# A change to a kernel

A Trainium2 kernel in Tile. Each change is traced through the code before it is run; then its result is given, and at the end why.

## The inputs

From the reference program:

~~~python
kernel_name = 'mk_recurrent_d1_jaxref_r8_9c4b99'
~~~

The reference program's inputs, by name, type and shape:

~~~text
L0_attn_u: float32 [2, 1024, 512]
L0_attn_Lambda_ri: float32 [64, 2]
L0_attn_p_ri: float32 [64, 2]
L0_attn_q_ri: float32 [64, 2]
L0_attn_Vc_ri: float32 [64, 64, 2]
L0_attn_Ct_ri: float32 [1, 64, 2]
L0_attn_Bp: float32 [64, 1]
L0_attn_D: float32 [1]
L0_attn_log_step: float32 [1]
L0_ffn_w1: float32 [1376, 512]
L0_ffn_w3: float32 [1376, 512]
L0_ffn_w2: float32 [512, 1376]
L0_ffn_lora_A1: float32 [16, 512]
L0_ffn_lora_B1: float32 [1376, 16]
L0_ffn_lora_A3: float32 [16, 512]
L0_ffn_lora_B3: float32 [1376, 16]
L0_ffn_lora_A2: float32 [16, 1376]
L0_ffn_lora_B2: float32 [512, 16]
~~~

## The kernel

This version passes the check below. Parts that the changes do not touch are left out, as marked.

~~~python
import heapq
import itertools
import math
from collections import deque
from contextlib import ExitStack
import concourse.bass as bass
import concourse.tile as tile
from concourse import mybir
from concourse.masks import make_identity, make_upper_triangular
from concourse._compat import with_exitstack
F32 = mybir.dt.float32
I32 = mybir.dt.int32
AF = mybir.ActivationFunctionType
ALU = mybir.AluOpType
P = 128
DIM = 512
NDC = DIM // P
NST = 64
HID = 1376
NHC = (HID + P - 1) // P
R = 16
LORA_SCALE = 32.0 / 16.0
EPS = 1e-5
TB = 512
NTT = TB // P
NPAIR = NHC // 2
LAST = 2 * NPAIR
LASTR = HID - LAST * P
HALF = DIM // 2
JW = 2 * P
# ... lines 31 to 37 stand in the diff
    nc.vector.tensor_scalar(
        y.bitcast(I32), v.bitcast(I32), -0.5, float(0x5F3759DF), ALU.mult, ALU.add
    )
    for _ in range(3):
        nc.vector.tensor_tensor(t, y, y, ALU.mult)
        nc.vector.scalar_tensor_tensor(t, t, -0.5, v, ALU.mult, ALU.mult)
        nc.vector.scalar_tensor_tensor(y, t, 1.5, y, ALU.add, ALU.mult)
    return y
def exp_neg(nc, pool, x, times):
    magic = 1.5 * 2.0**23
    n = pool.tile([P, 1], F32, tag="ex_n", name="ex_n")
    nx = pool.tile([P, 1], F32, tag="ex_x", name="ex_x")
    r = pool.tile([P, 1], F32, tag="ex_r", name="ex_r")
    p = pool.tile([P, 1], F32, tag="ex_p", name="ex_p")
    two_n = pool.tile([P, 1], I32, tag="ex_2n", name="ex_2n")
    nc.vector.tensor_scalar(nx, x, -1.0, None, ALU.mult)
    yield
    nc.vector.tensor_scalar(n, nx, math.log2(math.e), magic, ALU.mult, ALU.add)
    yield
    nc.vector.tensor_scalar(n, n, magic, None, ALU.subtract)
    yield
    nc.vector.tensor_scalar(n, n, -126.0, 127.0, ALU.max, ALU.min)
    yield
    nc.vector.scalar_tensor_tensor(r, n, -0.693359375, nx, ALU.mult, ALU.add)
    yield
    nc.vector.scalar_tensor_tensor(r, n, 2.12194440e-4, r, ALU.mult, ALU.add)
    yield
    nc.vector.tensor_scalar(
        p, r, 1.0 / math.factorial(8), 1.0 / math.factorial(7), ALU.mult, ALU.add
    )
    yield
    for k in range(6, -1, -1):
        nc.vector.tensor_scalar(p, p, r, 1.0 / math.factorial(k), ALU.mult, ALU.add)
        yield
    nc.vector.tensor_scalar(two_n, n, 127.0, 2.0**23, ALU.add, ALU.mult)
    yield
    out = pool.tile([P, 1], F32, tag="ex_out", name="ex_out")
    nc.vector.scalar_tensor_tensor(
        out, p, times, two_n.bitcast(F32), ALU.mult, ALU.mult
    )
    yield
    return out
# ... lines 80 to 100 left out
):
    nc = tc.nc
    NB = x.shape[0] // TB
    NSB = NB // 2
    NJ = TB // JW
    et = mybir.EngineType
    ctx.enter_context(
        tc.manual_schedule(engines={et.PE, et.DVE, et.Activation, et.Pool})
    )
    add, sub, mult = ALU.add, ALU.subtract, ALU.mult
    const = ctx.enter_context(tc.tile_pool(name="const", bufs=1))
    dram = ctx.enter_context(
        tc.tile_pool(name="dram", bufs=1, space=bass.MemoryType.DRAM)
    )
    small = ctx.enter_context(tc.tile_pool(name="small", bufs=2))
# ... lines 116 to 129 stand in the diff
    xpool = ctx.enter_context(tc.tile_pool(name="xpool", bufs=1))
    wpool = ctx.enter_context(tc.tile_pool(name="wpool", bufs=2))
    xr = xpool.tile([P, 3, NSB, 2, TB], F32, name="xr")
    tin = ctx.enter_context(ExitStack())
    tinpool = tin.enter_context(tc.tile_pool(name="tinpool", bufs=1, side="right"))
    up = ctx.enter_context(ExitStack())
    upool = up.enter_context(tc.tile_pool(name="upool", bufs=1))
    xt = upool.tile([P, 4, NSB, 2, TB], F32, name="xt")
    t_in = {
        i: tinpool.tile([P, 7, TB], F32, name=f"t_in{i}") for i in (6, 7, 4)
    }
    b12 = [
        upool.tile([P, 2, TB], F32, tag=tag, name=f"b12_{sb}")
# ... lines 143 to 149 stand in the diff
    def after(delay, what):
        at(now[0] + delay, what)
    count = itertools.count()
    def load_x(b):
        room = (None, None, t_in[4], t_in[6])[b]
        tiles = []
        for tt in range(NTT):
            t = value() if room is None else room[:, tt, :]
            nc.sync.dma_start(out=t, in_=x[bass.ds(b * TB + tt * P, P), :])
            tiles.append(t)
# ... lines 160 to 164 left out
        for tt in tiles:
# ... lines 166 to 168 left out
    def norm_root(b):
# ... lines 170 to 174 left out
        nc.vector.scalar_tensor_tensor(shift, mv[:, :, 0], -1.0, rstd, mult, mult)
        norms[b] = (rstd, shift)
    def normalize(b):
        rstd, shift = norms[b]
        for tt, t in enumerate(x_in[b]):
            one = slice(tt, tt + 1)
            if tt % 2 == 0:
                nc.scalar.activation(
                    t, t, AF.Identity, bias=shift[:, one], scale=rstd[:, one]
                )
            else:
                nc.gpsimd.tensor_scalar(t, t, rstd[:, one], shift[:, one], mult, add)
# ... lines 187 to 193 stand in the diff
                    x_in[b][tt][:, dc * P : (dc + 1) * P],
                    ident,
                )
            at_ = slice(tt * P, (tt + 1) * P)
            halves = ps.rearrange("p (c k t) -> p c k t", c=2, k=2)
            if low == 0:
                nc.scalar.copy(xr[:, 0:2, sb, :, at_], halves)
            else:
                nc.scalar.copy(b12[sb][:, :, at_], halves[:, 0])
                nc.scalar.copy(xr[:, 2, sb, :, at_], halves[:, 1])
    def outer_token_sum(sb, name):
        b11, b21, b22 = (xr[:, i, sb] for i in range(3))
        t = [xt[:, i, sb] for i in range(4)]
        one, other = {
# ... lines 208 to 214 left out
        for sb in range(NSB):
            nc.sync.dma_start(out=b12_dram[:, sb], in_=b12[sb])
        nc.sync.dma_start(out=i12_dram, in_=xr[:, :, 1, 0, :])
    def inner_token_sum(name, raw):
        src, lo, n = (xr, 0, 3) if raw else (xt, 3, 4)
        to = {i: t[:, lo : lo + n, :] for i, t in t_in.items()}
        b11, b21, b12_, b22 = (src[:, :, s, k, :] for s in range(2) for k in range(2))
# ... lines 222 to 236 left out
    def load_lora(srcs, queue):
        lora["d"] = const.tile([P, DIM], F32, tag="lo_d", name="lo_d")
        lora["h"] = const.tile([P, LSPLIT], F32, tag="lo_h", name="lo_h")
        for half, (lo, hi) in enumerate(((0, LSPLIT), (LSPLIT, HID))):
            for i, (d, h) in enumerate(srcs):
                rows = slice(32 * (len(srcs) * half + i), 32 * (len(srcs) * half + i) + R)
                queue.dma_start(out=lora["d"][rows, :], in_=d)
                queue.dma_start(out=lora["h"][rows, : hi - lo], in_=h[:, lo:hi])
    def lora_factors(group, n, lo, width):
        half = int(lo >= LSPLIT)
        rows = slice(32 * (n * half + group), 32 * (n * half + group) + R)
        lo -= half * LSPLIT
        return lora["d"][rows, :], lora["h"][rows, lo : lo + width]
    def lora_product(ps, v, dc, lo, n, start=True):
        d, h = lora_factors(v, 2, lo, n)
        nc.tensor.matmul(
            ps,
            lhsT=d[:, dc * P : (dc + 1) * P],
            rhs=h,
            start=start,
            stop=True,
            skip_group_check=True,
        )
    def merge(to, ps):
        nc.vector.scalar_tensor_tensor(to, ps, LORA_SCALE, to, mult, add)
    def load_pair(c):
        w = wpool.tile([P, 8, 2, 2, P], F32, tag="w", name="w")
        for v, src in enumerate((w1T, w3T)):
            for half in range(2):
                slot = (1, 2, 0, 3)[2 * v + half]
                rows = src[half * HALF : (half + 1) * HALF, 2 * c * P : 2 * (c + 1) * P]
                nc.sync.dma_start(
                    out=w[:, slot].rearrange("p k m h -> p k (m h)"),
# ... lines 270 to 284 stand in the diff
        )
        sums = {1: (s1, a21, a22, add), 2: (s2, s1, a11, sub), 3: (s3, a11, a21, sub)}
        sums[4] = (s4_, a12, s2, sub)
        for name in names:
            nc.vector.tensor_tensor(*sums[name])
    def inner_weight_sum(w, s, name):
        a11, a12, a21, a22 = (w[:, 1:, k, m, :] for m in range(2) for k in range(2))
        j = {1: 5, 2: 6, 3: 7, 4: 3}[name]
        s[j] = upool.tile([P, 7, P], F32, tag=f"s{j}", name=f"s{j}")
        first, second, op = {
            1: (a21, a22, add),
            2: (s.get(5), a11, sub),
            3: (a11, a21, sub),
            4: (a12, s.get(6), sub),
# ... lines 299 to 307 left out
        both = const.tile([P, 2, 2 * NDC * LASTR], F32, tag="w2b", name="last")
# ... lines 309 to 312 left out
        for v, src in enumerate((w1T, w3T)):
# ... lines 314 to 317 left out
    def lora_last():
        ps = [bank("y"), bank("y")]
# ... lines 320 to 325 left out
    def merge_last(w, s, ps):
        for v in range(2):
            merge(w[:, v].rearrange("p c h -> p (c h)"), ps[v][:, : NDC * LASTR])
        a11, a12, a21, a22 = (w[:, v, 2 * k : 2 * k + 2] for v in range(2) for k in range(2))
# ... lines 330 to 333 left out
        return [a11, a12, a22, *(s[:, i] for i in range(4))]
    w2 = {}
    def load_w2():
        load_lora(((b2T, a2),), nc.sync)
        w2["a"] = wpool.tile([P, 8, DIM], F32, tag="w", name="w2_a")
        w2["b"] = const.tile([P, 3, DIM], F32, tag="w2b", name="w2_b")
# ... lines 340 to 342 left out
        nc.sync.dma_start(
            out=w2["b"][:, :2], in_=w2T[8 * P : LAST * P, :].rearrange("(c p) d -> p c d", p=P)
        )
        nc.sync.dma_start(out=w2["b"][:LASTR, 2], in_=w2T[LAST * P :, :])
    def w2_chunk(fc):
# ... lines 348 to 354 stand in the diff
            lhsT=h,
            rhs=d,
            start=True,
            stop=True,
# ... lines 359 to 366 stand in the diff
        vc = s4["vc"] = s4_tile([NST, 2, 2, NST], "vc")
        for half in range(2):
            nc.sync.dma_start(out=vc[:, :, half, :], in_=vcT)
        bp_sb = s4["bp"] = s4_tile([NST, 1], "bp_sb")
# ... lines 371 to 377 stand in the diff
        )
# ... lines 379 to 394 stand in the diff
        nc.vector.scalar_tensor_tensor(im, cos, lam_i, sq, mult, sub)
        yield
        nc.vector.tensor_scalar(re, cos, lam_r, -1.0, mult, mult)
        yield
        nc.vector.tensor_tensor(den, re, re, mult)
        yield
        nc.vector.tensor_tensor(sq, im, im, mult)
        yield
        nc.vector.tensor_tensor(den, den, sq, add)
        yield
        for n in range(NDC):
            nc.vector.reciprocal(den[:, n * P : (n + 1) * P], den[:, n * P : (n + 1) * P])
            yield
        res = den
        nc.vector.tensor_tensor(res[:NST, :], re[:NST, :], den[:NST, :], mult)
# ... lines 410 to 416 stand in the diff
                lhsT=s4["vc"][:, c, :, :].rearrange("m h n -> m (h n)"),
                rhs=s4["bp"],
                start=True,
                stop=True,
            )
# ... lines 422 to 428 stand in the diff
        v = s4_tile([P, 2, 2, 2], "v4")
        tmp = s4_tile([P, 2], "vtmp")
        for i in range(2):
            xr_, xi = par[:, 2 + 2 * i : 3 + 2 * i], par[:, 3 + 2 * i : 4 + 2 * i]
            nc.vector.tensor_scalar(tmp, y[:, 1, :], xi, None, mult)
            yield
            nc.vector.scalar_tensor_tensor(v[:, i, :, 0], y[:, 0, :], xr_, tmp, mult, add)
            yield
            nc.vector.tensor_scalar(tmp, y[:, 0, :], xi, None, mult)
            yield
            nc.vector.scalar_tensor_tensor(v[:, i, :, 1], y[:, 1, :], xr_, tmp, mult, sub)
            yield
        v4 = v.rearrange("p a b c -> p (a b) c")
        wv = s4_tile([P, 4, 2], "wv")
        nc.vector.tensor_copy(wv[:NST], v4[:NST])
        yield
        nc.vector.tensor_scalar(wv[NST:, :, 0], v4[NST:, :, 1], -1.0, None, mult)
        yield
        nc.vector.tensor_copy(wv[NST:, :, 1], v4[NST:, :, 0])
        yield
        s4["res"], s4["wv"] = res, wv
# ... lines 450 to 458 stand in the diff
                lhsT=s4["res"][:, lc * P : (lc + 1) * P],
                rhs=s4["wv"].rearrange("p v c -> p (v c)"),
                start=True,
                stop=True,
            )
# ... lines 464 to 470 stand in the diff
        def op(name, a, b, o):
            t = s4_tile([P, NDC], name)
            nc.vector.tensor_tensor(t, a, b, o)
            yield
            return t
        mul = mult
        dr = yield from op("dr", k11r, cos, mul)
        nc.vector.tensor_scalar(dr, dr, 1.0, None, add)
        yield
        di = yield from op("di", k11i, cos, mul)
        nr = yield from op("nr", k10r, cos, mul)
        ni = yield from op("ni", k10i, cos, mul)
        d2 = yield from op("d2", (yield from op("t0", dr, dr, mul)), (yield from op("t1", di, di, mul)), add)
        nc.vector.reciprocal(d2, d2)
        yield
        qr = yield from op("qr", (yield from op("t2", nr, dr, mul)), (yield from op("t3", ni, di, mul)), add)
        qi = yield from op("qi", (yield from op("t4", ni, dr, mul)), (yield from op("t5", nr, di, mul)), sub)
        nc.vector.tensor_tensor(qr, qr, d2, mul)
        yield
        nc.vector.tensor_tensor(qi, qi, d2, mul)
        yield
        mr = yield from op("mr", (yield from op("t6", k01r, qr, mul)), (yield from op("t7", k01i, qi, mul)), sub)
        mi = yield from op("mi", (yield from op("t8", k01r, qi, mul)), (yield from op("t9", k01i, qr, mul)), add)
        er = yield from op("er", k00r, mr, sub)
# ... lines 495 to 501 stand in the diff
            for i, (f, g, o) in enumerate(((a_i, a_r, add), (a_r, a_i, sub))):
                tz = s4_tile([P, P], "tz")
                nc.vector.tensor_scalar(tz, e_i, f, None, mul)
                yield
                nc.vector.scalar_tensor_tensor(z[i][:, lc, :], e_r, g, tz, mul, o)
                yield
        s4["z"] = z
        yield from pause(8)
# ... lines 510 to 516 stand in the diff
                e_r, e_i = edft[:, 0, lc, :], edft[:, 1, lc, :]
                z_r, z_i = zr[:, lc, :], zi[:, lc, :]
                for sign, z, e in (
                    ((0, z_r, e_r), (1, z_i, e_i)),
                    ((1, z_i, e_r), (1, z_r, e_i)),
                    ((1, z_r, e_r), (0, z_i, e_i)),
                    ((0, z_i, e_r), (0, z_r, e_i)),
                )[lc * t1 % 4]:
                    terms[sign].append((z, e))
            for sign, ps in enumerate((plus, minus)):
                for n, (z, e) in enumerate(terms[sign]):
                    nc.tensor.matmul(
                        ps[:, t1 * P : (t1 + 1) * P],
                        lhsT=z,
                        rhs=e,
                        start=n == 0,
                        stop=n == len(terms[sign]) - 1,
                    )
            yield
        yield from pause(3)
# ... lines 537 to 543 stand in the diff
        nc.vector.scalar_tensor_tensor(
            conv[:, :P], ident, s4["par"][:, 9:10], conv[:, :P], mult, add
        )
        yield
    def product(ps, pairs, first):
        for i, (lhsT, rhs) in enumerate(pairs):
            nc.tensor.matmul(
                ps,
                lhsT=lhsT,
                rhs=rhs,
                start=first and i == 0,
                stop=i == len(pairs) - 1,
                skip_group_check=True,
            )
    class Chain:
        def __init__(self, pairs, rows, keep, got):
            self.pairs, self.rows, self.keep, self.got = pairs, rows, keep, got
        def snapshot(self, o):
            t = self.keep(o)[: self.rows, :]
            nc.scalar.copy(t, self.x)
            return t
        def total(self, o, t):
            nc.vector.tensor_tensor(t, t, self.y, add)
            self.got(o, t)
        def step(self, i):
            rows = self.rows
# ... lines 570 to 576 stand in the diff
                self.w = bank("w")[:rows, :]
                nc.scalar.copy(self.w, self.x)
            elif i == 2:
                after(1.2, lambda: self.got(11, self.w))
            elif i == 6:
                self.s2 = self.snapshot(21)
            elif i == 5:
                s4_ = self.snapshot(22)
                after(2.1, lambda: self.total(22, s4_))
            elif i == 3:
                after(1.2, lambda: self.got(12, self.x))
            elif i == 4:
                after(1.2, lambda: self.total(21, self.s2))
    def store_g(g, rows, chunk, sb, low):
        nc.sync.dma_start(
            out=g_dram[sb * NJ : (sb + 1) * NJ, :rows, chunk, low, :].rearrange(
                "j p t -> p j t"
            ),
            in_=g.rearrange("p (j t) -> p j t", j=NJ),
        )
    class Gate:
        def __init__(self, rows, chunk, sb):
# ... lines 599 to 605 stand in the diff
        def silu(self, o, c, src):
            nc.scalar.activation(c, c if src is None else src, AF.Silu)
            self.c[o] = c
            self.pair_up()
        def pair_up(self):
            for low, (one, three) in enumerate(((11, 21), (12, 22))):
                if one in self.c and three in self.c:
                    g, act = self.c.pop(three), self.c.pop(one)
                    nc.gpsimd.tensor_tensor(g, act, g, mult)
                    store_g(g, self.rows, self.chunk, self.sb, low)
    def last_chain(ab, sb):
        a, gate = ab, Gate(LASTR, LAST, sb)
        def pairs(i):
            n = B_AT[i]
            b = xr[:, n, sb] if n < 3 else xt[:, n - 3, sb]
            return [(a[A_AT[i]][:, k, :], b[:, k, :]) for k in range(2)]
        def got(o, c):
            if o < 20:
                gate.put(o, value("c")[:LASTR, :], c)
            else:
                gate.put(o, c)
        return Chain(pairs, LASTR, lambda o: value(), got)
    def pair_chains(c, w, s, order):
        st = {}
        def at(name, o):
            key, n = (name + "_one", o - 11) if o < 20 else (name + "_three", o - 21)
            if key not in st:
                st[key] = upool.tile(
                    [P, 2, TB], F32, tag=key, name=key, bufs=2 if key == "ua_three" else 1
                )
            return st[key][:, n, :]
        def plus(o, to, a, b):
            (nc.vector if o < 20 else nc.gpsimd).tensor_tensor(to, a, b, add)
        def chain(j):
# ... lines 640 to 651 left out
            def got(o, m):
# ... lines 653 to 660 left out
                elif early3:
                    held = st["early3"][1]
                    held[o] = m
                    if o < 20:
                        held[o] = value("c")
                        nc.scalar.copy(held[o], m)
                else:
                    if j == 5:
                        plus(o, ua, ua, m)
                    t = value("c") if o < 20 else m
                    plus(o, t, ua if j in (2, 3) else at("u3", o), m)
                    gate.put(o, t)
                    if j == 5 and "early3" in st:
                        g3, held = st["early3"]
                        plus(o, held[o], held[o], ua)
# ... lines 676 to 683 stand in the diff
                lhsT=lhs[sc // 2][:, sb, sc % 2, tok],
                rhs=conv[:, : DIM - sc * P],
                start=(sc == 0),
                stop=(sc == NDC - 1),
            )
        return y
    def add_chain(n, ch, places=PLACES):
        made = []
        def step(i):
            if not made:
                made.append(ch())
            made[0].step(i)
        for i, p in places:
            at(7 * n + p, lambda i=i: step(i))
# ... lines 698 to 706 left out
    w_pair, s_pair = {0: load_pair(0)}, {c: {} for c in range(NPAIR)}
    x_in[2], x_in[3] = load_x(2), load_x(3)
    w_pair[1] = load_pair(1)
    for b in range(2):
        norm_stats(b, range(NTT))
        norm_root(b)
        normalize(b)
        if b == 0:
            ps_last = lora_last()
# ... lines 716 to 723 stand in the diff
                pairs_made[c] = pair_chains(c, w_pair[c], s_pair[c], orders[c])
            return pairs_made[c][n]
        return make
    pairs_made, orders = {}, {}
    for c in range(NPAIR):
# ... lines 729 to 744 stand in the diff
        at(18.6 + 0.3 * name, lambda name=name: outer_token_sum(1, name))
    at(20.1, spill)
    at(4.4, lambda: norm_stats(2, range(4)))
    at(5.4, lambda: norm_stats(3, range(2)))
    at(8.3, lambda: norm_stats(3, range(2, 4)))
    for b in (2, 3):
        at(8.5, lambda b=b: norm_root(b))
        at(9.5 + b, lambda b=b: normalize(b))
        for i in range(2):
            at(10.5 + 2 * b + i, lambda b=b, i=i: transpose(b, range(2 * i, 2 * i + 2)))
    for name, when in ((1, 12.7), (2, 13.7), (4, 14.7), (3, 33.3)):
        at(when, lambda name=name: inner_weight_sum(w_pair[0], s_pair[0], name))
    for name, raw, when in (
# ... lines 758 to 760 left out
        (2, False, 24.6),
        (4, True, 26.6),
        (4, False, 29.6),
        (1, True, 34.6),
# ... lines 765 to 801 stand in the diff
                (3, ready(7)),
                (1, ready(5)),
                (2, ready(5) + 1),
                (4, max(ready(3), ready(5) + 2)),
            ):
                at(
                    when,
                    lambda nx=nx, name=name: inner_weight_sum(w_pair[nx], s_pair[nx], name),
                )
        else:
# ... lines 812 to 844 stand in the diff
            ]
# ... lines 846 to 964 stand in the diff
    lp, lc, j = np.arange(P)[:, None], np.arange(NDC)[None, :], np.arange(P)
    l = 4 * lp + lc
    cos, sin = np.cos(np.pi * l / DIM), np.sin(np.pi * l / DIM)
    turn = 2.0 * np.pi * (l[:, :, None] * j % DIM) / DIM
    return {
        "half_row": np.concatenate([cos.T.ravel(), sin.T.ravel()])[None, :].astype(np.float32),
        "half_col": np.stack([cos, sin, cos / DIM, sin / DIM], axis=1).astype(np.float32),
        "dft": np.stack([np.cos(turn), np.sin(turn)], axis=1).astype(np.float32),
    }
def kernel(**inputs):
    import numpy as np
    import concourse.bacc as bacc
    from concourse.bass_utils import run_bass_kernel_spmd
# ... lines 978 to 1018 left out
    shape, dtype = _OUT
# ... lines 1020 to 1026 left out
~~~

## The check

Each version is built for the chip and then run in the instruction-level simulator with its race detector on. The run must end, and the outputs must be finite and agree with the reference within bounds. A version can fail by a data race, a semaphore race, a deadlock, NaN or inf, wrong values, a read of memory that it has not written, or a refusal by the build. The simulator fills memory that was never written with NaN and refuses most reads of bytes that still belong to an earlier tile. Tile gives a tile its slot at its first write; tiles of one tag take their slots in the order in which the code first writes them, while other ready work may be reordered; a deadlock over slots is found when the kernel is built. The race detector takes semaphore waits and drains, with what follows from them, as order. Queue order serves between TensorE's matmuls and transposes, except in the row-tile case below; on another engine it does not order a compute instruction's write after an earlier compute instruction's read, whatever the distance. It also counts as data races, when nothing orders them, two engines on one PSUM bank and 32-partition quadrant, reads included; two matmuls from different row tiles of one tiling mode into one bank and quadrant; and two Pool instructions in which different Q7 cores both read or both write the same 16 partitions, the cores being counted from each operand's start partition. A wait on an engine's compute instruction covers its earlier compute instructions. Most reads of SBUF or PSUM bytes last written under another tensor's name are refused, padding included.

## Change 1, to the kernel above

~~~diff
--- before.py
+++ after.py
@@ -31,7 +31,8 @@
 LSPLIT = 6 * P
 A_AT = {1: 0, 2: 1, 3: 6, 4: 2, 5: 3, 6: 4, 7: 5}
 B_AT = {1: 0, 2: 1, 3: 2, 4: 6, 5: 3, 6: 4, 7: 5}
-PLACES = ((1, 0), (6, 3), (7, 5), (5, 6), (2, 8), (3, 9), (4, 11))
+PLACES = ((1, 0), (6, 3), (7, 5), (5, 6), (2, 8), (3, 9), (4, 18))
+SOON = ((1, 0), (6, 3), (7, 5), (5, 6), (2, 8), (3, 9), (4, 11))
 def newton_rsqrt(nc, pool, v, shape):
     y = pool.tile(shape, F32, tag="rs_y", name="rs_y")
     t = pool.tile(shape, F32, tag="rs_t", name="rs_t")
@@ -116,14 +117,18 @@
     psum = ctx.enter_context(
         tc.tile_pool(name="psum", bufs=1, space=bass.MemoryType.PSUM)
     )
-    banks = {"x": 2, "y": 2, "w": 2, "aux": 2}
+    banks = {"x": 2, "y": 2, "w": 2, "aux": 1, "z": 1}
     def bank(tag):
         return psum.tile([P, 512], F32, tag=tag, name=tag, bufs=banks[tag])
-    def aux():
-        return bank("aux")
+    turns = {}
+    def turn(*tags):
+        turns[tags] = turns.get(tags, -1) + 1
+        return bank(tags[turns[tags] % len(tags)])
     g_dram = dram.tile([NSB * NJ, P, NHC, 2, JW], F32, name="g_dram")
     b12_dram = dram.tile([P, NSB, 2, TB], F32, name="b12_dram")
     i12_dram = dram.tile([P, 3, TB], F32, name="i12_dram")
+    UNITS, HOLD = 2 * NSB * NJ, NSB * NJ
+    o_dram = dram.tile([HOLD, 2, P, DIM], F32, name="o_dram")
     ident = const.tile([P, P], F32, name="ident")
     tri = const.tile([P, P], F32, name="tri")
     conv = const.tile([P, DIM], F32, name="conv")
@@ -143,7 +148,7 @@
         for sb, tag in enumerate(("u3_one", "u3_three"))
     ]
     def value(tag="s"):
-        return upool.tile([P, TB], F32, tag=tag, name=tag, bufs={"s": 8, "c": 4}[tag])
+        return upool.tile([P, TB], F32, tag=tag, name=tag, bufs={"s": 10, "c": 4}[tag])
     events, now = [], [0.0]
     def at(place, what):
         heapq.heappush(events, (place, next(count), what))
@@ -187,7 +192,7 @@
     def transpose(b, tiles):
         sb, low = divmod(b, 2)
         for tt in tiles:
-            ps = aux()
+            ps = turn("aux", "z")
             for dc in range(NDC):
                 nc.tensor.transpose(
                     ps[:, dc * P : (dc + 1) * P],
@@ -270,15 +275,13 @@
                     in_=rows.rearrange("(k p) h -> p k h", p=P),
                 )
         return w
-    def merge_pair(c, w, half, tag="aux"):
-        ps = [bank(tag), bank(tag)]
+    def merge_pair(c, w, half, v, tag="aux"):
+        ps = bank(tag)
         for k in range(2):
-            for v in range(2):
-                n = slice(k * 2 * P, (k + 1) * 2 * P)
-                lora_product(ps[v][:, n], v, 2 * half + k, 2 * c * P, 2 * P, k == 0)
-        for v in range(2):
-            to = w[:, (1, 2, 0, 3)[2 * v + half]].rearrange("p k m h -> p (k m h)")
-            after(1.6 + v, lambda to=to, v=v: merge(to, ps[v]))
+            n = slice(k * 2 * P, (k + 1) * 2 * P)
+            lora_product(ps[:, n], v, 2 * half + k, 2 * c * P, 2 * P, k == 0)
+        to = w[:, (1, 2, 0, 3)[2 * v + half]].rearrange("p k m h -> p (k m h)")
+        after(1.6, lambda: merge(to, ps))
     def outer_weight_sums(w, names=(1, 2, 3, 4)):
         a21, a11, a12, a22, s1, s2, s3, s4_ = (
             w[:, i].rearrange("p k m h -> p (k m h)") for i in range(8)
@@ -348,7 +351,7 @@
         return w2["a"][:, fc] if fc < 8 else w2["b"][: P if fc < LAST else LASTR, fc - 8]
     def merge_down(fc):
         rows = P if fc < LAST else LASTR
-        ps = aux()
+        ps = bank("aux")
         d, h = lora_factors(0, 1, fc * P, rows)
         nc.tensor.matmul(
             ps[:rows, :],
@@ -359,8 +362,8 @@
         )
         after(1.6, lambda: merge(w2_chunk(fc), ps[:rows, :]))
     s4 = {}
-    def s4_tile(shape, name, **kw):
-        return upool.tile(shape, F32, name=name, **kw)
+    def s4_tile(shape, name):
+        return work.tile(shape, F32, name=name, bufs=1)
     def s4_loads():
         par = s4["par"] = s4_tile([P, 10], "par")
         nc.sync.dma_start(out=par, in_=s4_par)
@@ -371,7 +374,7 @@
         nc.sync.dma_start(out=bp_sb, in_=bp)
         hcol = s4["hcol"] = s4_tile([P, 4, NDC], "hcol")
         nc.sync.dma_start(out=hcol, in_=half_col)
-        s4["trig"] = const.tile([P, 3, DIM], F32, tag="w2b", name="trig")
+        s4["trig"] = s4_room().rearrange("p (a l) -> p a l", a=3)
         nc.sync.dma_start(
             out=s4["trig"][:, :2].rearrange("p a l -> p (a l)"),
             in_=half_row.to_broadcast([P, 2 * DIM]),
@@ -379,16 +382,14 @@
     def pause(n):
         for _ in range(n):
             yield
-    s4_held = []
-    def s4_bank():
-        s4_held.append(aux())
-        return s4_held[-1]
+    def s4_room():
+        return room["w"][:, 5 * DIM :]
     def s4_resolvent():
         par, trig = s4["par"], s4["trig"]
         cos, sin, im = (trig[:, i, :] for i in range(3))
         lam_r, lam_i = par[:, 0:1], par[:, 1:2]
-        two_over_step = yield from exp_neg(nc, upool, par[:, 8:9], 2.0)
-        den = s4_tile([P, DIM], "den", tag="s4u")
+        two_over_step = yield from exp_neg(nc, work, par[:, 8:9], 2.0)
+        den = const.tile([P, DIM], F32, tag="lo_d", name="den")
         re, sq = cos, sin
         nc.vector.tensor_scalar(sq, sin, two_over_step, None, mult)
         yield
@@ -410,7 +411,7 @@
         yield
         nc.vector.tensor_tensor(res[NST:, :], im[NST:, :], den[NST:, :], mult)
         yield
-        pb = s4_bank()
+        pb = bank("aux")
         for c in range(2):
             nc.tensor.matmul(
                 pb[:, c : c + 1],
@@ -422,7 +423,6 @@
         yield from pause(3)
         y = s4_tile([P, 2, 2], "y")
         nc.vector.tensor_copy(y[:, :, 0], pb[:, 0:2])
-        s4_held.clear()
         yield
         nc.vector.tensor_copy(y[:, :, 1], par[:, 6:8])
         yield
@@ -450,9 +450,9 @@
         yield from pause(8)
     def s4_roots():
         hcol = s4["hcol"]
-        edft = s4["edft"] = const.tile([P, 3, NDC, P], F32, tag="w2b", name="edft")
+        edft = s4["edft"] = s4_room().rearrange("p (a c j) -> p a c j", a=3, c=NDC)
         nc.sync.dma_start(out=edft[:, :2], in_=dft)
-        ps = s4_bank()
+        ps = bank("aux")
         for lc in range(NDC):
             nc.tensor.matmul(
                 ps[:, lc * 8 : (lc + 1) * 8],
@@ -464,7 +464,6 @@
         yield from pause(3)
         k = s4_tile([P, NDC, 8], "k")
         nc.vector.tensor_copy(k.rearrange("p c v -> p (c v)"), ps[:, : NDC * 8])
-        s4_held.clear()
         yield
         k00r, k00i, k01r, k01i, k10r, k10i, k11r, k11i = (k[:, :, i] for i in range(8))
         cos, sin, cos_l, sin_l = (hcol[:, i, :] for i in range(4))
@@ -495,7 +494,7 @@
         ei = yield from op("ei", k00i, mi, sub)
         ar = yield from op("ar", (yield from op("u0", er, cos_l, mul)), (yield from op("u1", ei, sin_l, mul)), sub)
         ai = yield from op("ai", (yield from op("u2", er, sin_l, mul)), (yield from op("u3_", ei, cos_l, mul)), add)
-        z = (edft[:, 2], s4_tile([P, NDC, P], "zi", tag="s4u"))
+        z = (edft[:, 2], room["zi"].rearrange("p (c j) -> p c j", c=NDC))
         for lc in range(NDC):
             e_r, e_i = edft[:, 0, lc, :], edft[:, 1, lc, :]
             a_r, a_i = ar[:, lc : lc + 1], ai[:, lc : lc + 1]
@@ -510,7 +509,7 @@
     def s4_matrix():
         edft = s4["edft"]
         zr, zi = s4["z"]
-        plus, minus = s4_bank(), s4_bank()
+        plus, minus = bank("aux"), bank("z")
         for t1 in range(NDC):
             terms = {0: [], 1: []}
             for lc in range(NDC):
@@ -537,7 +536,6 @@
         nc.vector.tensor_copy(conv, minus)
         yield
         nc.vector.tensor_tensor(conv, plus, conv, sub)
-        s4_held.clear()
         yield
         nc.vector.tensor_tensor(conv[:, :P], conv[:, :P], tri, mult)
         yield
@@ -570,7 +568,7 @@
             if i == 1:
                 self.x = bank("x")[:rows, :]
             elif i == 7:
-                self.y = bank("y")[:rows, :]
+                self.y = turn("y", "y", "z")[:rows, :]
             to = self.w if i == 2 else self.y if i in (7, 4) else self.x
             product(to, self.pairs(i), i in (1, 7))
             if i == 1:
@@ -599,7 +597,7 @@
             self.rows, self.chunk, self.sb, self.c = rows, chunk, sb, {}
         def put(self, o, c, src=None):
             if o < 20:
-                after(0.7, lambda: self.silu(o, c, src))
+                after(1.4, lambda: self.silu(o, c, src))
             else:
                 self.c[o] = c
                 self.pair_up()
@@ -676,8 +674,8 @@
                         g3.put(o, held[o])
             return Chain(pairs, P, keep, got)
         return [chain(j) for j in order]
-    def conv_product(lhs, sb, tok):
-        y = aux()
+    def conv_product(lhs, sb, tok, tag):
+        y = bank(tag)
         for sc in range(NDC):
             nc.tensor.matmul(
                 y[:, sc * P :],
@@ -716,8 +714,9 @@
         transpose(b, range(NTT))
     ab_last = merge_last(w_last, s_last, ps_last)
     now[0] = -2.2
-    merge_pair(0, w_pair[0], 0, "w")
-    merge_pair(0, w_pair[0], 1)
+    for half, tags in enumerate((("w", "w"), ("aux", "z"))):
+        for v in range(2):
+            merge_pair(0, w_pair[0], half, v, tags[v])
     def pair_chain(c, n):
         def make():
             if c not in pairs_made:
@@ -729,16 +728,17 @@
         orders[c] = (1, 2, 6, 7, 5, 3, 4)
     orders[0] = (1, 2, 3, 6, 7, 5, 4)
     orders[NPAIR - 1] = (1, 2, 6, 7, 4, 5, 3)
-    early = dict(PLACES)
-    add_chain(0, lambda: last_chain(ab_last, 0), {**early, 2: 2}.items())
-    add_chain(1, pair_chain(0, 0), {**early, 1: -6, 2: -4.5}.items())
-    add_chain(2, pair_chain(0, 1))
-    add_chain(3, lambda: last_chain(ab_last, 1))
+    soon = dict(SOON)
+    add_chain(0, lambda: last_chain(ab_last, 0), {**soon, 2: 2}.items())
+    add_chain(1, pair_chain(0, 0), {**soon, 1: -6, 2: -4.5}.items())
+    add_chain(2, pair_chain(0, 1), SOON)
+    add_chain(3, lambda: last_chain(ab_last, 1), SOON)
     for n in range(2, 7):
         add_chain(n + 2, pair_chain(0, n))
     for c in range(1, NPAIR):
         for n in range(7):
-            add_chain(2 + 7 * c + n, pair_chain(c, n))
+            hurry = n == 6 if c == NPAIR - 2 else n > 1 and c == NPAIR - 1
+            add_chain(2 + 7 * c + n, pair_chain(c, n), SOON if hurry else PLACES)
     for name in (1, 2, 3, 4):
         at(0.5, lambda name=name: outer_token_sum(0, name))
         at(3.2, lambda name=name: outer_weight_sums(w_pair[0], (name,)))
@@ -765,37 +765,23 @@
         (1, False, 36.6),
     ):
         at(when, lambda name=name, raw=raw: inner_token_sum(name, raw))
-    s4_work = itertools.chain.from_iterable(
-        f() for f in (s4_resolvent, s4_roots, s4_matrix)
-    )
-    free = []
-    def s4_step():
-        if not any(lo <= now[0] <= hi for lo, hi in free):
-            next(s4_work, None)
-    def s4_give_way():
-        while s4_held:
-            next(s4_work)
     for c in range(NPAIR):
         t0 = 14 + 49 * c
         def ready(j):
             n = orders[c].index(j)
-            return 7 * (n + (2 if c == 0 and n > 1 else 0)) + (0 if c == 0 else t0) + 18.3 - 7 * (
-                c > 0
-            )
+            return 7 * (n + (2 if c == 0 and n > 1 else 0)) + (7 if c == 0 else t0) + 18.3
         if c + 1 < NPAIR:
             nx = c + 1
             def step(what, *args, nx=nx):
                 return lambda: what(nx, w_pair[nx], *args)
             if c > 0:
-                at(t0 + 5, lambda nx=nx: w_pair.update({nx: load_pair(nx)}))
-            t1 = t0 + (24 if c == 0 else 12)
-            free.append((t1 + 0.4, t1 + 7))
-            at(t1 + 0.4, s4_give_way)
-            at(t1 + 0.5, step(merge_pair, 0))
-            at(t1 + 4.5, step(merge_pair, 1))
+                at(t0 + 11.5, lambda nx=nx: w_pair.update({nx: load_pair(nx)}))
+            t1 = t0 + 21
+            for n in range(4):
+                at(t1 + 2.5 * n, step(merge_pair, n // 2, n % 2))
             for name in (1, 2, 3, 4):
                 at(
-                    t1 + 7.4 + name,
+                    t1 + 9 + 1.5 * name,
                     lambda nx=nx, name=name: outer_weight_sums(w_pair[nx], (name,)),
                 )
             for name, when in (
@@ -812,33 +798,52 @@
             at(t0 + 5, load_w2)
             for fc in range(NHC):
                 at(t0 + 13.5 + 2 * fc, lambda fc=fc: merge_down(fc))
-        if c == 0:
-            at(t0 + 40, s4_loads)
-        elif c < 4:
-            for n in range(49):
-                at(t0 + n + 0.6, s4_step)
-    g_in, second = {}, {}
-    def load_g(pool, grp, chunks):
+    g_in, room = {}, {}
+    def flat(t):
+        return t.rearrange("p a t -> p (a t)")
+    def load_g(grp, chunks):
         if grp not in g_in:
-            g_in[grp] = pool.tile([P, NHC, 2, JW], F32, tag="g2", name="g2", bufs=1)
+            if grp % 2 == 0:
+                g_in[grp] = [
+                    t[:, : n * DIM].rearrange("p (c m t) -> p c m t", c=n, m=2)
+                    for t, n in ((flat(t_in[4]), 6), (room["w"], NHC - 6))
+                ]
+            else:
+                g = work.tile([P, NHC, 2, JW], F32, tag="g2", name="g2", bufs=1)
+                g_in[grp] = [g[:, :6], g[:, 6:]]
         for lo in chunks:
             rows, hi = (P, lo + 2) if lo < LAST else (LASTR, NHC)
-            nc.sync.dma_start(
-                out=g_in[grp][:rows, lo:hi], in_=g_dram[grp, :rows, lo:hi]
-            )
-    def second_stage():
-        tin.close()
-        pool = second["pool"] = ctx.enter_context(
-            tc.tile_pool(name="second", bufs=1, side="right", reuse_waits="tile")
-        )
-        b12 = second["b12"] = pool.tile([P, NSB, 2, TB], F32, name="b12_again")
+            piece = g_in[grp][lo // 6]
+            lo_, hi_ = lo % 6, lo % 6 + hi - lo
+            nc.sync.dma_start(out=piece[:rows, lo_:hi_], in_=g_dram[grp, :rows, lo:hi])
+    def g_part(grp, m, k):
+        return [p[:, k : k + 2 * n - 1 : 2, m] for p, n in zip(g_in[grp], (3, 2))]
+    def group_sums(grp):
+        s = work.tile([P, 3, NPAIR, JW], F32, tag="s2", name="s2", bufs=2)
+        s2, s3, s4_ = ([s[:, n, :3], s[:, n, 3:]] for n in range(3))
+        a11, a12, a21, a22 = (g_part(grp, m, k) for m in range(2) for k in range(2))
+        sums = [
+            [
+                lambda t=t: nc.vector.tensor_tensor(*t, op)
+                for t, op in (
+                    ((s3[i], a11[i], a21[i]), sub),
+                    ((a21[i], a21[i], a22[i]), add),
+                    ((s2[i], a21[i], a11[i]), sub),
+                    ((s4_[i], a12[i], s2[i]), sub),
+                )
+            ]
+            for i in range(2)
+        ]
+        return (a11, a12, a22, a21, s2, s3, s4_, g_in[grp][1][:LASTR, LAST - 6]), sums
+    def second_tokens():
+        b12 = flat(t_in[7])[:, 3 * DIM - HALF : 7 * DIM - HALF].rearrange(
+            "p (s k t) -> p s k t", s=NSB, k=2
+        )
         nc.sync.dma_start(out=b12, in_=b12_dram)
-        load_g(pool, 0, [LAST, 0, 2, 4, 6, 8])
-        tw3 = wpool.tile([P, 3, NPAIR, HALF], F32, tag="w", name="tw3")
-        tw1 = pool.tile([P, NPAIR, HALF], F32, name="tw1")
-        wld = pool.tile([P, HALF], F32, name="wld")[:LASTR, :]
+        room["b12"] = b12
+    def second_weights():
         pieces = ((w2["a"], 0, 4), (w2["b"], 4, 1))
-        b11, b21, b12_, b22 = (
+        b11, b21, b12, b22 = (
             [
                 t[:, k : k + 2 * m - 1 : 2, n * HALF : (n + 1) * HALF]
                 for t, _, m in pieces
@@ -846,119 +851,180 @@
             for n in range(2)
             for k in range(2)
         )
-        tw = [tw3[:, 0], tw3[:, 1], tw3[:, 2], tw1]
-        cut = [[t[:, lo : lo + m] for _, lo, m in pieces] for t in tw]
-        for to, one, other in (
-            (0, b12_, b11),
-            (1, b22, cut[0]),
-            (2, b22, b12_),
-            (3, b21, cut[1]),
+        t2, t3, t4 = (
+            t.rearrange("p (c d) -> p c d", d=HALF)
+            for t in (
+                flat(t_in[6])[:, : 5 * HALF],
+                flat(t_in[6])[:, 5 * HALF : 10 * HALF],
+                flat(t_in[7])[:, : 5 * HALF],
+            )
+        )
+        cut = [[t[:, lo : lo + m] for _, lo, m in pieces] for t in (t2, t3, t4)]
+        for n, (to, one, other) in enumerate(
+            ((cut[1], b22, b12), (b12, b12, b11), (cut[0], b22, b12), (cut[2], b21, cut[0]))
         ):
-            for n, abc in enumerate(zip(cut[to], one, other)):
+            for i, abc in enumerate(zip(to, one, other)):
                 after(
-                    1.5 + 2 * to + n, lambda abc=abc: nc.vector.tensor_tensor(*abc, sub)
+                    2 * n + i, lambda abc=abc: nc.vector.tensor_tensor(*abc, sub)
                 )
         wl = [w2_chunk(LAST)[:, n * HALF : (n + 1) * HALF] for n in range(2)]
-        nc.vector.tensor_tensor(wld, wl[0], wl[1], sub)
-        second["w"] = [
+        wld = flat(t_in[6])[:LASTR, 10 * HALF : 11 * HALF]
+        after(8, lambda: nc.vector.tensor_tensor(wld, wl[0], wl[1], sub))
+        room["b"] = [
             [w2_chunk(k + 2 * c)[:, n * HALF : (n + 1) * HALF] for c in range(NPAIR)]
             for n in range(2)
             for k in range(2)
         ]
-        second["tw"] = [[t[:, c] for c in range(NPAIR)] for t in tw]
-        second["wl"] = [*wl, wld]
-    at(14 + 49 * (NPAIR - 1) + 41, second_stage)
+        room["t"] = [room["b"][2], *([t[:, c] for c in range(NPAIR)] for t in (t2, t3, t4))]
+        room["wl"] = [*wl, wld]
+    def second_g():
+        room["w"] = wpool.tile([P, 8 * DIM], F32, tag="w", name="room")
+        room["zi"] = flat(t_in[4])[:, 6 * DIM :]
+        load_g(0, [0, 2, 4, LAST, 6])
+    t0 = 14 + 49 * (NPAIR - 1)
+    at(t0 + 33.5, second_tokens)
+    at(t0 + 36.5, second_weights)
+    at(t0 + 40, second_g)
     while events:
         now[0], _, what = heapq.heappop(events)
         what()
     nc.sync.dma_start(out=xr[:, :, 1, 0, :], in_=i12_dram)
     up.close()
     work = ctx.enter_context(tc.tile_pool(name="work2", bufs=2, reuse_waits="tile"))
-    b11, b21, b12_, b22 = second["w"]
-    tw, (wl0, wl1, wld) = second["tw"], second["wl"]
-    def group_sums(grp):
-        g = g_in[grp]
-        s = work.tile([P, 4, NPAIR, JW], F32, tag="s2", name="s2", bufs=2)
-        a11, a12, a21, a22 = (
-            g[:, k:LAST:2, m, :] for m in range(2) for k in range(2)
-        )
-        parts = [
-            lambda n=n, a=a, b=b, op=op: nc.vector.tensor_tensor(s[:, n], a, b, op)
-            for n, a, b, op in (
-                (0, a21, a22, add),
-                (1, s[:, 0], a11, sub),
-                (2, a11, a21, sub),
-                (3, a12, s[:, 1], sub),
-            )
-        ]
-        return (a11, a12, a22, s, g[:LASTR, LAST]), deque(parts)
-    def unit(grp, j, read, parts):
-        sb, jj = divmod(grp, NJ)
-        a11, a12, a22, s, gl = read
-        tt = jj * (JW // P) + j
-        tok, cut = slice(tt * P, (tt + 1) * P), slice(j * P, (j + 1) * P)
+    b11, b21, _, b22 = room["b"]
+    tw, (wl0, wl1, wld) = room["t"], room["wl"]
+    lhs = [[xr[:, 0], xr[:, 1]], [room["b12"], xr[:, 2]]]
+    s4_work = itertools.chain.from_iterable(
+        f() for f in (s4_resolvent, s4_roots, s4_matrix)
+    )
+    def silu(to, src):
+        nc.scalar.activation(to, src, AF.Silu)
+    class Place:
+        def __init__(self, u):
+            self.u, (grp, j) = u, divmod(u, 2)
+            self.sb, jj = divmod(grp, NJ)
+            tt = jj * (JW // P) + j
+            self.tok, self.cut = slice(tt * P, (tt + 1) * P), slice(j * P, (j + 1) * P)
+            self.rows = [bass.ds((2 * self.sb + h) * TB + tt * P, P) for h in range(2)]
+        def load_in(self):
+            self.xin = [
+                work.tile([P, DIM], F32, tag="xin", name="xin", bufs=4) for _ in range(2)
+            ]
+            for h in range(2):
+                nc.sync.dma_start(out=self.xin[h], in_=x[self.rows[h], :])
+        def gates(self):
+            self.o = [
+                work.tile([P, DIM], F32, tag="o", name="o", bufs=8) for _ in range(2)
+            ]
+        def conv(self, h, tag):
+            return conv_product(lhs[h], self.sb, self.tok, tag)
+        def set_aside(self, h):
+            nc.sync.dma_start(out=o_dram[self.u, h], in_=self.o[h])
+        def take_back(self):
+            self.gates()
+            for h in range(2):
+                nc.sync.dma_start(out=self.o[h], in_=o_dram[self.u, h])
+        def result(self, h, y, cols=slice(0, DIM), last=False):
+            o = self.o[h][:, cols]
+            nc.vector.tensor_tensor(o, o, y[:, cols], mult)
+            (nc.vector if last else nc.gpsimd).tensor_tensor(o, o, self.xin[h][:, cols], add)
+            nc.sync.dma_start(out=out[self.rows[h], cols], in_=o)
+    def unit(u, read, parts, held):
+        a11, a12, a22, s1, s2, s3, s4_, gl = read
+        pl = Place(u)
+        cut, last = pl.cut, u == UNITS - 1
         xb = bank("x")[:, :HALF]
         wy = bank("y")
         wb, yb = wy[:, :HALF], wy[:, HALF:]
-        o0, o1 = (work.tile([P, DIM], F32, tag="o", name="o", bufs=6) for _ in range(2))
-        xin = [work.tile([P, DIM], F32, tag="xin", name="xin", bufs=4) for _ in range(2)]
-        rows = [bass.ds((2 * sb + h) * TB + tt * P, P) for h in range(2)]
-        for h in range(2):
-            nc.sync.dma_start(out=xin[h], in_=x[rows[h], :])
+        pl.gates()
+        o0, o1 = pl.o
+        if u >= HOLD:
+            pl.load_in()
+        lo, hi = slice(0, HALF), slice(HALF, DIM)
         def mul(ps, a, b, start=False, more=()):
-            product(
-                ps, [(a[:, c, cut], b[c]) for c in range(NPAIR)] + list(more), start
-            )
+            chunks = [t[:, c, cut] for t in a for c in range(t.shape[1])]
+            product(ps, list(zip(chunks, b)) + list(more), start)
             if parts:
                 parts.popleft()()
+            if u < HOLD:
+                for _ in range(5):
+                    next(s4_work, None)
         def snapshot(name):
             t = work.tile([P, HALF], F32, tag=name, name=name, bufs=2)
             nc.scalar.copy(t, xb)
             return t
-        def silu(to, src):
-            nc.scalar.activation(to, src, AF.Silu)
-        def result(o, y, h):
-            nc.vector.tensor_tensor(o, o, y, mult)
-            nc.gpsimd.tensor_tensor(o, o, xin[h], add)
-            nc.sync.dma_start(out=out[rows[h], :], in_=o)
-        first = grp == 0 and j == 0
-        if first:
-            y0 = conv_product(lhs[0], sb, tok)
         mul(xb, a11, b11, True)
-        s1 = snapshot("z1")
+        z1 = snapshot("z1")
         mul(wb, a12, b21, True, [(gl[:, 0, cut], wl0)])
-        nc.vector.tensor_tensor(o0[:, :HALF], s1, wb, add)
-        mul(xb, s[:, 1], tw[1])
-        s2 = snapshot("z2")
-        silu(o0[:, :HALF], o0[:, :HALF])
-        mul(yb, s[:, 2], tw[2], True, [(gl[:, 1, cut], wl1)])
-        mul(xb, s[:, 0], tw[0])
-        s4_ = snapshot("z4")
-        nc.vector.tensor_tensor(o1[:, HALF:], s4_, yb, add)
-        if not first:
-            y0 = conv_product(lhs[0], sb, tok)
-        mul(xb, s[:, 3], b22, False, [(gl[:, 0, cut], wl1)])
-        silu(o0[:, HALF:], xb)
-        y1 = conv_product(lhs[1], sb, tok)
-        result(o0, y0, 0)
-        mul(yb, a22, tw[3], False, [(gl[:, 1, cut], wld)])
-        nc.vector.tensor_tensor(o1[:, :HALF], s2, yb, add)
+        nc.vector.tensor_tensor(o0[:, lo], z1, wb, add)
+        if held:
+            held.result(0, held.conv(0, "w"))
+        mul(xb, s2, tw[1])
+        z2 = snapshot("z2")
+        silu(o0[:, lo], o0[:, lo])
+        if held:
+            held.result(1, held.conv(1, "w"))
+        mul(yb, s3, tw[2], True, [(gl[:, 1, cut], wl1)])
+        mul(xb, s1, tw[0])
+        z4 = snapshot("z4")
+        nc.vector.tensor_tensor(o1[:, hi], z4, yb, add)
+        p3 = xb, s4_, b22, False, [(gl[:, 0, cut], wl1)]
+        p4 = yb, a22, tw[3], False, [(gl[:, 1, cut], wld)]
+        if last:
+            silu(o1[:, hi], o1[:, hi])
+            y = [pl.conv(0, "aux"), pl.conv(1, "z")]
+            pl.result(1, y[1], hi)
+            pl.result(0, y[0], lo)
+            mul(*p4)
+            nc.vector.tensor_tensor(o1[:, lo], z2, yb, add)
+            silu(o1[:, lo], o1[:, lo])
+            mul(*p3)
+            pl.result(1, y[1], lo)
+            silu(o0[:, hi], xb)
+            pl.result(0, y[0], hi, True)
+            return
+        y0 = pl.conv(0, "aux") if u >= HOLD else None
+        mul(*p3)
+        silu(o0[:, hi], xb)
+        if u >= HOLD:
+            y1 = pl.conv(1, "z")
+            pl.result(0, y0)
+        else:
+            pl.set_aside(0)
+        mul(*p4)
+        nc.vector.tensor_tensor(o1[:, lo], z2, yb, add)
         silu(o1, o1)
-        result(o1, y1, 1)
-    lhs = [[xr[:, 0], xr[:, 1]], [second["b12"], xr[:, 2]]]
-    read, parts = group_sums(0)
-    while parts:
-        parts.popleft()()
-    for grp in range(NSB * NJ):
-        ahead = grp + 1 < NSB * NJ
-        if ahead:
-            pool = second["pool"] if grp % 2 else work
-            load_g(pool, grp + 1, range(0, NHC, 2))
-        unit(grp, 0, read, deque())
-        if ahead:
-            following, parts = group_sums(grp + 1)
-        unit(grp, 1, read, parts)
-        read = following
+        if u >= HOLD:
+            pl.result(1, y1)
+        else:
+            pl.set_aside(1)
+    read, sums = group_sums(0)
+    for part in sums[0] + sums[1]:
+        part()
+    s4_loads()
+    held = {}
+    for u in range(UNITS):
+        grp, j = divmod(u, 2)
+        ahead = grp + 1 < UNITS // 2
+        if u + 1 >= HOLD and u + 1 < UNITS:
+            held[u + 1] = Place(u + 1 - HOLD)
+            held[u + 1].take_back()
+        if u in held:
+            held[u].load_in()
+        if ahead and j == 0:
+            load_g(grp + 1, range(0, NHC, 2))
+        parts = deque()
+        if ahead and j == 1:
+            following, sums = group_sums(grp + 1)
+            parts = deque(sums[0] + sums[1])
+        unit(u, read, parts, held.get(u))
+        while parts:
+            parts.popleft()()
+        if u == HOLD - 1:
+            for _ in s4_work:
+                pass
+        if j == 1:
+            read = following
 _OUT = ((2, 1024, 512), "float32")
 def _tables():
     import numpy as np
~~~

### Trace

1. The diff, hunk by hunk:
- `PLACES` moves product 4 to 18; `SOON` is the old table.
- PSUM tags become x 2, y 2, w 2, aux 1, z 1. `turn` rotates tags; `o_dram` is new, with `UNITS` and `HOLD`.
- Tag "s" goes from 8 to 10 bufs.
- `transpose`, `merge_pair` and `merge_down` take single banks.
- The S4 tiles move to `work`, `den` to tag "lo_d", `trig`/`edft` into `room["w"]`, `zi` into the end of `t_in4`.
- `Chain` takes y from y, y, z; the silu delay is 1.4; `conv_product` gets a tag.
- The pair schedule and load times change.
- `load_g` writes two pieces for an even group and a "g2" tile for an odd group. `second_stage` becomes `second_tokens`, `second_weights` and `second_g`.
- The final phase becomes eight units, the first four set aside in DRAM.

2. PSUM count: 2+2+2+1+1 = 8 banks of 512 fp32, which is all of PSUM. In the steady chain order, y is taken at offset 5 of each 7-step chain, at 5, 12, 19 (z), 26. The first is last written at 18 and read by `total(21)` at 19.2. The fourth chain returns to the first y slot at 26, after that read. The x bank is taken at 0 and read last by `got(12)` near 10.2; its slot returns at 14. Both close.

3. Sizes of the views. With `x.shape[0]` = 2048 (from the output 2 x 1024 rows), `NB` = 4, `NSB` = 2, `NJ` = 2, `HOLD` = 4, `UNITS` = 8. `NHC` = 11, `NPAIR` = 5, `LAST` = 10, `LASTR` = 96.
`t_in4` holds 3584 columns; group piece 0 takes 6*512 = 3072 and `zi` takes the last 512. `room["w"]` holds 4096; piece 1 takes 5*512 = 2560 and `trig`/`edft` take 2560 to 4096, which is 3*512. No overlap.
In `t_in7`, t4 takes 0 to 1280 and b12 takes 1280 to 3328. In `t_in6`, t2, t3 and wld take 0 to 2816. All fit in 3584.

4. Final-phase space per partition: xr 24 KiB, wpool 32, tinpool 42, const about 14, g2 22, s2 2*15 = 30, o 16, xin 8, z1/z2/z4 6, total 194 KiB before the small S4 tiles. That is under roughly 208 KiB. In the first phase "s" gains 4 KiB while the S4 tiles leave `upool` (two 2 KiB-class tiles and the small ones), so growth there is small and the full total has unprinted parts.

5. "o" slots (8). Units 0, 1, 2 take slots 0 to 5; `held[4].take_back()` at u=3 takes 6 and 7; unit 3 takes 0 and 1, after unit 0 was stored. At u=4 held[5] takes 2 and 3, and unit 4 takes 4 and 5. Unit 7 takes 6 and 7. `o_dram[0]` is stored in unit 0 before it is read at u=3. The xin tiles go two for held and two for the unit, four slots. No slot cycle shows.

6. S4 banks. During u<4 no unit takes aux or z, since `y0 = pl.conv(0, "aux") if u >= HOLD else None`. `plus, minus = bank("aux"), bank("z")` are used by no unit up to `for _ in s4_work: pass` at u=3. `conv` is then complete before `held[4]` uses it in unit 4. Its convolutions use "w", free in this phase. `den` follows the last LoRA use in tag "lo_d"; `room` follows `w_pair[4]` in tag "w". Closed.

7. Who writes group 0's chunks in `room["w"]`? The allocation and loads are
`room["w"] = wpool.tile([P, 8 * DIM], F32, tag="w", name="room")` and
`load_g(0, [0, 2, 4, LAST, 6])`.
Trips: lo=0, 2, 4 give piece 0 indices 0:2, 2:4, 4:6. lo=10 gives `lo // 6` = 1, `lo_` = 4, `hi_` = 5. lo=6 gives piece 1, indices 0:2.
No trip has lo=8, so piece 1 indices 2:4, which are columns 1024 to 2047 of `room`, are not written. The removed line had `[LAST, 0, 2, 4, 6, 8]`.

8. Is lo=8 supplied later? The only other call is `load_g(grp + 1, range(0, NHC, 2))` under `ahead and j == 0`. With grp=0 that loads group 1 into "g2". Group 2 is the next even group, and its piece 1 load is issued at u=2, which does not precede the reads of group 0. Between the event loop and `group_sums(0)` stand only the i12 reload, `up.close()`, the work pool and definitions. The S4 writes into `room` start at column 2560. The gap is not filled.

9. Who reads it? `g_part` uses `p[:, k : k + 2 * n - 1 : 2, m]` with n=2 for piece 1: k=0 gives indices 0 and 2, k=1 gives 1 and 3. Indices 2 and 3 are chunks 8 and 9. In `group_sums(0)` the first sum of part i=1 is `(s3[i], a11[i], a21[i])`, reading both. `for part in sums[0] + sums[1]: part()` runs all of them before unit 0. The later sum `a21 = a21 + a22` reads the same gap. `mul(xb, a11, b11, True)` in unit 0 also reads index 2 as weights.

10. What do those bytes hold? The slot belonged to `w_pair[4]` ("w" allocations 0,1,2,3,4, w2_a, room alternate over two slots, so room takes pair 4's slot). They were last written under another tile's name, and the check refuses such a read. The fault is independent of timing: no store or semaphore wait supplies the missing DMA.

11. Remaining places. `second_weights` updates b12 in place only after t3 = b22 - b12 has read it; t2 = b22 - (b12 - b11) and t4 = b21 - t2 follow in order. The last unit writes both bands of o0 and o1 before their results. No earlier certain failure shows, although the tight first-phase space and the many bank orders leave a small chance of a build refusal or slot cycle.

12. Weighing: the missing load of chunks 8 and 9 of group 0 is certain on every schedule and is met at the first group's sums. The forecast is a refused read of bytes that still belong to an earlier tile.

Verdict before the run: it reads memory that it has not written, or goes out of bounds (chance of passing: 3 in 100).

### Result

The version read memory that it had not written, or went out of bounds.

~~~text
RuntimeError: Attempt to read data for sbuf tensor room_1541 (id: 204) accessed memory that's potentially conflicting with
  - w_1174 (line 268, id: 161)
~~~

## Trying a fix

Steps 7 to 10 found it: `room_1541` (id 204) is read where `w_1174` (id 161, line 268) still owns bytes, chunks 8 and 9. Their load must follow pair 4's stores for group 0, likely ending at `t0 + 40.2`; extending `second_g`'s list at `t0 + 40` would be too early.

~~~diff
--- before.py
+++ after.py
@@ -886,4 +886,5 @@
     at(t0 + 36.5, second_weights)
     at(t0 + 40, second_g)
+    at(t0 + 41, lambda: load_g(0, [8]))
     while events:
         now[0], _, what = heapq.heappop(events)
~~~

The added call fills piece 1 indices 2:4 before `group_sums(0)`, at the place `t0 + 41` where the passing version loaded chunk 8. Product 4 of pair 4 keeps the `SOON` offsets in the chains after the first two, and the later silu likely still stores by 40.2. No tile or slot is added, and the build already accepted the other loads into `room`. The remaining risk is a second fault in the final phase, which the failed run may not have reached. Chance of passing: 86 in 100.

The patched version gave wrong values.

~~~text
output 0 (2, 1024, 512): relative error 1.058e+00 (under 2e-2 is asked for); farthest at (0, 993, 246): -120.65835571289062 for -0.48536181449890137
~~~

### A second try, on top of the first

The refused read of `room_1541` is gone, and a second fault that it hid now shows: the run ends with relative error 1.058, where under 2e-2 is asked for. In `group_sums` the change wrote `lambda t=t: nc.vector.tensor_tensor(*t, op)`. Only `t` is bound when the lambda is made; `op` is looked up when it is called, after the comprehension has ended on its last entry, `sub`. The second entry, which asks for `add`, therefore leaves `a21 - a22` in `a21` instead of `a21 + a22`. This wrong `s1` also enters `s2` and `s4_`, and so the products of every unit, including that of row 993 of the first 1024. The removed version bound `op=op`; a repair must bind it again. The other printed deferred lambdas bind their loop values or capture fixed locals.

~~~diff
--- before.py
+++ after.py
@@ -825,5 +825,5 @@
         sums = [
             [
-                lambda t=t: nc.vector.tensor_tensor(*t, op)
+                lambda t=t, op=op: nc.vector.tensor_tensor(*t, op)
                 for t, op in (
                     ((s3[i], a11[i], a21[i]), sub),
~~~

With `op` bound, the four sums become a11 - a21, a21 + a22, s1 - a11 and a12 - s2, which match the removed version's sums; the in-place weight differences match its `tw` too. No tile, slot or access pattern changes, so build, races and space should stand as in the last run. What remains is a further value error in the S4 or held-unit paths, or in left-out lines, which looks unlikely. Chance of passing: 93 in 100.

The patched version passed the check.

The runs confirm both faults: the first patch ended the refused read, and the second, added to it, passes; the patched version was not run on a chip. Both edits cure, and keep the whole change. "would be too early" in the first cause rests in part on left-out lines of `pair_chains` and was not tested: no run put chunk 8 in the list at `t0 + 40`. The `op=op` edit was not run alone.

## Why change 1 failed

Two rules decide the case. A chunk has to be loaded under the name through which it is read: a list entry below `LAST` covers two chunks and `LAST` covers one, so a shortened list leaves a hole that no semaphore fills. Before the change a full list protected these reads.

A name that a lambda does not bind as a default is looked up when the lambda is called. The removed `group_sums` was protected by its defaults.

A chip would be harmed by both: group 0 would multiply old weights as gate values, and every group would use a difference for a sum (neither was run there).

The trace in hindsight. The forecast was right. Steps 7 to 10 decided it: the missing trip `lo=8`, the reader in `group_sums(0)` and the old owner all agree with the message.

Step 9 is false in "The later sum `a21 = a21 + a22`": the lambda takes `op` when called, when it is the last one, `sub`, so the code computes a21 - a22. The trace thus missed a wrong-values fault, which the patched version repairs. Its "reading both" does not hold for the two indices: `a11` and `a21` both have k=0, so that sum reads index 2 (chunk 8) only, and index 3 is first read through `a22`.

Step 4 is false in "two 2 KiB-class tiles": `den` and `zi` shared `tag="s4u"` in a pool with `bufs=1`, so one such slot left `upool`.

The build went through, which settles the doubt in step 11 about space and slot cycles.

To carry over. When a load is split by an explicit list of chunks, expand every entry into the indices it writes and compare them with the reader's slices. In lambdas built by a comprehension and run later, check that each loop variable they use is bound when the lambda is made, as a default does.
